# A change to a kernel

A Trainium2 kernel in raw Bass. Each change is traced through the code before it is run; then its result is given, and at the end why.

## The inputs

From the reference program:

~~~python
kernel_name = 'mk_vit_tower_d1_tok_img1024_r4_ebd50e'
~~~

The reference program's inputs, by name, type and shape:

~~~text
x: float32 [64, 3, 256, 256]
L0_tok_scharr: float32 [2, 1, 3, 3]
L0_attn_w: float32 [256]
L0_attn_u: float32 [256]
L0_attn_time_mix_k: float32 [1, 1, 256]
L0_attn_time_mix_v: float32 [1, 1, 256]
L0_attn_time_mix_r: float32 [1, 1, 256]
L0_attn_Wk: float32 [256, 256]
L0_attn_Wv: float32 [256, 256]
L0_attn_Wr: float32 [256, 256]
L0_attn_Wo: float32 [256, 256]
L0_ffn_Wg: float32 [8, 256]
L0_ffn_ln_scale: float32 [8, 256]
L0_ffn_ln_bias: float32 [8, 256]
L0_ffn_W1: float32 [8, 256, 64]
L0_ffn_b1: float32 [8, 64]
L0_ffn_W2: float32 [8, 64, 256]
L0_ffn_b2: float32 [8, 256]
~~~

## The kernel

This version passes the check below. Parts that the changes do not touch are left out, as marked.

~~~python
import concourse.bass as bass
from concourse import mybir
from contextlib import ExitStack
F32 = mybir.dt.float32
F32R = mybir.dt.float32r
BF16 = mybir.dt.bfloat16
ALU = mybir.AluOpType
ACT = mybir.ActivationFunctionType
AXIS_X = mybir.AxisListType.X
GRAY_WEIGHTS = (0.2989, 0.587, 0.114)
LN_EPS = 1e-5
NEVER = -1e38
BONUS_CAP = 40.0
MASK_OUT = -float(2 ** 40)
LOAD, GRAY, EDGE, WKV, PROJ, FFN = range(6)
# ... lines 16 to 26 stand in the diff
    def is_step(self, n):
        return isinstance(self.j, int) and UNROLL * self.j + self.u == n
    def first(self):
        return self.is_step(0)
    def has(self, stage):
        return not isinstance(self.j, int) or 0 <= UNROLL * self.j + self.u - stage < self.pairs
    def has_later(self, stage):
        return self.has(stage) and (not isinstance(self.j, int) or UNROLL * self.j + self.u - stage >= FIRST)
    def buf(self, stage, n=2):
        return (self.u - stage) % n
# ... lines 37 to 42 left out
def vision_layer(nc, x, scharr, w, u, time_mix_k, time_mix_v, time_mix_r, Wk, Wv, Wr, Wo,
                 Wg, ln_scale, ln_bias, W1, b1, W2, b2, out):
    B, NCOL, T, D = x.shape
    E, _, H = W1.shape
    P = 128
    PAIRS = B // 2
    HALF = T // P
    CH = D // P
    NB = HALF * 2
    NM = E * H // P
    assert T == 256 and D == 256 and NCOL == 3 and E == 8 and E * H == 512
    assert PAIRS % UNROLL == 0 and PAIRS // UNROLL >= 2
    ROW_W, ROW_U, ROW_TM = 0, 2, (4, 6, 8)
    ROW_SCALE, ROW_BIAS, ROW_B1 = 10, 10 + E * CH, 10 + 2 * E * CH
    ROWS = ROW_B1 + NM
    ROW_TILE = 32
    TILES = T // ROW_TILE
    PITCH = D + 2
    IMAGE = (T + 2) * PITCH
    TAPS = 3 * ROW_TILE + 6
    X_DMAS = 10
    gray_dram = nc.dram_tensor("gray_dram", [2, 2, T + 2, PITCH], F32).ap()
    with ExitStack() as ctx:
        def sb(name, shape, dt=F32):
            return ctx.enter_context(nc.sbuf_tensor(name, shape, dt))
        def sem(name):
            return ctx.enter_context(nc.semaphore(name))
        planes = [sb(f"planes{i}", [P, NB, 2, D]) for i in range(2)]
        pool_turn = sb("pool_turn", [P, 1])
        rows_in = [sb(f"rows_in{i}", [P, TILES, 2, D]) for i in range(2)]
# ... lines 73 to 91 left out
        resid = [sb(f"resid{i}", [P, NB, D]) for i in range(4)]
# ... lines 93 to 95 left out
        route = sb("route", [P, NB, P], BF16)
# ... lines 97 to 107 left out
        ident = sb("ident", [P, P])
        ident_bf = sb("ident_bf", [P, P], BF16)
        taps = sb("taps", [P, 3, ROW_TILE])
        conv_w = sb("conv_w", [P, 2, ROW_TILE])
# ... lines 112 to 121 left out
        mask_rows = sb("mask_rows", [P, E * H], BF16)
# ... lines 123 to 126 left out
        eps = sb("eps", [P, 2])
        descending = sb("descending", [P, E])
        scharr_dj = sb("scharr_dj", [P, 6])
        w_raw = [t[:, h:h + 2, :] for t, h in ((gate, 0), (gate, 2), (bonus, 0), (normed2, 0))]
        wg_raw = edge[3][0:E, 0, :]
        params_raw = edge[3][0:ROWS, 1, 0:P]
        b2_raw = edge[3][:, 2, :]
# ... lines 134 to 144 stand in the diff
        BANK_HIDDEN, BANK_NORMED2, BANK_Y, BANK_NORMED = (0, 6, 7, 1), (3, 6), (0, 2), (7, 1)
        BANK_LOGITS_T, BANK_LOGITS, BANK_ROUTE = 0, 5, 2
        BANK_W, BANK_PARAMS, BANK_EXPERTS = (0, 5, 6, 6), 3, 0
        logits = bank[BANK_LOGITS][:, 0:P].rearrange("p (b e) -> p b e", b=NB)[:, :, 0:E]
        route_ps = bank[BANK_ROUTE][:, 0:256].bitcast(BF16)
# ... lines 150 to 159 stand in the diff
        s_b2_in = sem("b2_in")
        s_cleared, s_built = sem("cleared"), sem("built")
        s_dve_setup, s_act_setup, s_pe_setup = sem("dve_setup"), sem("act_setup"), sem("pe_setup")
        blue_in = [sem(f"blue_in{i}") for i in range(2)]
        s_red, s_green, s_turn = sem("red"), sem("green"), sem("turn")
        rows_loaded = [sem(f"rows_loaded{i}") for i in range(2)]
        stored = [sem(f"stored{i}") for i in range(4)]
        s_scaled = sem("scaled")
        s_edge_ps, s_abs, s_edge = sem("edge_ps"), sem("abs"), sem("edge_done")
        s_stats, s_moments, s_log_var, s_rstd = [[sem(f"{n}{i}") for i in range(2)] for n in (
            "stats", "moments", "log_var", "rstd")]
        s_shift, s_normed, s_normed_ps, s_normed_t = sem("shift"), sem("normed"), sem("normed_ps"), sem("normed_t")
        s_diff, s_mix_k, s_mix_v, s_mix_r = sem("diff"), sem("mix_k"), sem("mix_v"), sem("mix_r")
        s_k_ps, s_v_ps, s_r_ps, s_v, s_gate = sem("k_ps"), sem("v_ps"), sem("r_ps"), sem("v"), sem("gate")
        s_max, s_gap, s_fresh_arg, s_decay_arg = [sem(n) for n in (
            "max_done", "gap_done", "fresh_arg", "decay_arg")]
        s_den_state, s_den, s_fresh_v, s_num_state = [sem(n) for n in (
            "den_state_done", "den_done", "fresh_v_done", "num_state_done")]
        s_log_den, s_recip, s_gated, s_rwkv = [sem(n) for n in (
            "log_den", "recip", "gated", "rwkv_done")]
        s_wo_ps, s_resid = sem("wo_ps"), sem("resid_done")
        s_normed2, s_normed2_ps, s_normed2_t = sem("normed2_done"), sem("normed2_ps"), sem("normed2_t_done")
        s_normed2_lo = sem("normed2_lo_done")
        s_fresh = sem("fresh_done")
        s_bonus = sem("bonus_done")
        s_high_k = sem("high_k")
        s_low_k = sem("low_k")
        s_logits_ps, s_logits_t, s_logits = sem("logits_ps"), sem("logits_t_done"), sem("logits_done")
        s_best, s_hits, s_ranked, s_best_rank, s_route, s_route_ps, s_route_t = [sem(n) for n in (
            "best_done", "hits", "ranked", "best_rank_done", "route", "route_ps", "route_t")]
        s_hidden_ps, s_masked, s_hidden, s_y_ps, s_result = [sem(n) for n in (
            "hidden_ps", "masked", "hidden_done", "y_ps", "result_done")]
# ... lines 192 to 208 stand in the diff
                src = bass.AP(gray_dram.tensor, base + PITCH + dj,
                              [[PITCH, ROW_TILE], [ROW_TILE * PITCH, TILES], [1, D]])
                eng.dma_start(rows_in[buf][ROW_TILE * dj:ROW_TILE * (dj + 1), :, i, :], src
                              ).then_inc(rows_loaded[buf], 16)
            for k in range(2):
                src = bass.AP(gray_dram.tensor, base + k * (ROW_TILE + 1) * PITCH,
                              [[1, 3], [ROW_TILE * PITCH, TILES], [1, D]])
                first = 3 * ROW_TILE + 3 * k
# ... lines 217 to 222 stand in the diff
                    setup_before[i]()
                step(Step(0, i, PAIRS))
            for i in range(UNROLL):
                if UNROLL + i in setup_before:
                    setup_before[UNROLL + i]()
                step(Step(1, i, PAIRS))
            with eng.Fori(2, PAIRS // UNROLL) as j:
                for i in range(UNROLL):
                    step(Step(j, i, PAIRS))
            for i in range(FFN):
                step(Step(PAIRS // UNROLL, i, PAIRS))
        block = ctx.enter_context(nc.Block())
        @block.sync
        def _(sp):
            def load_plane(plane, j, c, buf):
                first = j * (UNROLL * 2) + 2 * c
                for half in range(HALF):
                    src = x[bass.ds(first, 2), plane, half * P:(half + 1) * P, :]
                    sp.dma_start(planes[buf][:, 2 * half:2 * half + 2, plane, :], src.rearrange("n p w -> p n w")
                                 ).then_inc(planes_in[buf], 16)
            def load_blue(j, c, buf):
                for half in range(HALF):
# ... lines 245 to 265 stand in the diff
                sp.dma_start(wg_raw, Wg).then_inc(s_wg_in, 16)
                sp.dma_start(w2_sb[:, :, :], W2.rearrange("e h d -> (e h) d").rearrange("(m p) d -> p m d", p=P)
                             ).then_inc(s_w2_in, 16)
            def step(at):
# ... lines 270 to 277 stand in the diff
                    wait(sp, rows_loaded[b], at.dma_count(LOAD, X_DMAS, back=2))
                    load_blue(at.j, at.u, b)
                if at.has_later(GRAY):
                    b = at.buf(GRAY)
# ... lines 282 to 287 stand in the diff
                    b = at.buf(FFN, 4)
                    for half in range(HALF):
                        wait(sp, s_result, at.count(FFN, 2, half + 1))
# ... lines 291 to 335 stand in the diff
            for t in (fresh, decay):
                pool.memset(t[:, :, 0:1], 0.0)
            for e in range(E):
# ... lines 339 to 348 stand in the diff
                b = at.buf(GRAY)
                wait(pool, s_turn, at.count(GRAY, 2, 0, back=FIRST))
                wait(pool, blue_in[b], at.dma_count(GRAY, HALF, back=FIRST))
                wait(pool, s_scaled, at.count(GRAY, 2, 2, back=FIRST))
                pool.tensor_tensor(pool_turn[:, :], pool_turn[:, :], pool_turn[:, :], ALU.add).then_inc(s_turn, 1)
                for half in range(HALF):
                    pool.dma_start(gray_rows(b, half), planes[b][:, 2 * half:2 * half + 2, 0, :], accum_op=ALU.add
                                   ).then_inc(s_red, 16)
                wait(pool, s_turn, at.count(GRAY, 2, 1, back=FIRST))
                wait(pool, s_red, at.count(GRAY, 16 * HALF, 16 * HALF, back=FIRST))
                pool.tensor_tensor(pool_turn[:, :], pool_turn[:, :], pool_turn[:, :], ALU.add).then_inc(s_turn, 1)
                for half in range(HALF):
                    pool.dma_start(gray_rows(b, half), planes[b][:, 2 * half:2 * half + 2, 1, :], accum_op=ALU.add
                                   ).then_inc(s_green, 16)
            run_steps(pool, step)
        @block.vector
        def _(dve):
            own = [0]
            def done(ins):
# ... lines 368 to 406 stand in the diff
                dve.tensor_scalar(cap_less_u[:, :], params[:, ROW_U:ROW_U + CH], -1.0, BONUS_CAP,
                                  ALU.mult, ALU.add)
                dve.wait_ge(s_pe_setup, PE_PROJECTIONS)
                for i in range(3):
                    scale_weights(i, 1.0)
                dve.wait_ge(s_act_setup, 1)
                done(dve.tensor_scalar(neg_exp_w[:, :], exp_w[:, :], -1.0, None, ALU.mult))
                assert own[0] == SETUP_PROJECTIONS
            def scale_weights(i, scale):
                done(dve.tensor_scalar(w_t[i][:, :, :].rearrange("p a d -> p (a d)"), bank[BANK_W[i]][:, :],
                                       scale, None, ALU.mult))
                if i in SPLIT:
# ... lines 419 to 424 stand in the diff
                    done(dve.tensor_tensor(w1_scaled[:, ct, :].rearrange("p (e h) -> p e h", e=E),
                                           w1_raw[:, ct, :].rearrange("p (e h) -> p e h", e=E),
                                           cols.unsqueeze(2).to_broadcast([P, E, H]), ALU.mult))
                done(dve.tensor_copy(w1_hi[:, :, :], w1_scaled))
                done(dve.tensor_tensor(w1_lo[:, :, :], w1_scaled, w1_hi[:, :, :].bitcast(F32), ALU.subtract))
# ... lines 430 to 435 stand in the diff
                    for i in range(2):
                        rows = slice(64 * i, 64 * i + 64)
                        col = m * E + 2 * m + i
                        ins = dve.tensor_tensor(b1_full[rows, m:m + 1], b1_ps[rows, col:col + 1],
                                                params[rows, ROW_B1 + m:ROW_B1 + m + 1], ALU.add)
                done(ins)
                dve.wait_ge(s_b2_in, 48)
                b2_high = b2_parts[:, :]
                done(dve.tensor_copy(b2_mid, b2_raw))
                done(dve.tensor_tensor(b2_rest, b2_raw, b2_mid, ALU.subtract))
                done(dve.tensor_copy(b2_high[0:E, :], b2_mid[0:E, :]))
# ... lines 447 to 451 left out
            def edge_sum(half, at):
                if not at.has(EDGE):
                    return
                if half == 0:
                    wait(dve, s_abs, at.count(EDGE, 4, 2))
                elif half == 1:
                    wait(dve, s_abs, at.count(EDGE, 4, 4))
                hh = edge[at.buf(EDGE, 4)][:, 2 * half:2 * half + 2, :].rearrange("p i w -> p (i w)")
                dve.tensor_tensor(hh, hh, abs_a[:, half, :], ALU.add).then_inc(s_edge, 1)
            def edge_stats(at):
                if not at.has(EDGE):
                    return
                wait(dve, s_edge, at.count(EDGE, 2, 2))
# ... lines 465 to 480 left out
            def edge_shift(at):
                if not at.has(EDGE):
                    return
                wait(dve, s_rstd[0], at.count(EDGE, 1, 1))
                dve.scalar_tensor_tensor(out=neg_shift[:, :], in0=moments[0][:, :, 0], scalar=-1.0,
                                         in1=rstd[0][:, :], op0=ALU.mult, op1=ALU.mult).then_inc(s_shift, 1)
            def step_difference(at):
                if not at.has(EDGE):
                    return
                wait(dve, s_normed_t, at.count(EDGE, 2, 2))
                dve.tensor_tensor(step_diff[:, :, :], normed_t[:, :, 1:T + 1], normed_t[:, :, 0:T],
                                  ALU.subtract).then_inc(s_diff, 1)
            def mix(i, stage, mix_done, at):
# ... lines 494 to 497 left out
                for ct in range(CH):
                    seg = slice(2 * ct, 2 * ct + 2)
                    ins = dve.scalar_tensor_tensor(
# ... lines 501 to 520 left out
            def gap_of(ct, at):
# ... lines 522 to 524 left out
                dve.tensor_tensor(gap[:, 2 * ct:2 * ct + 2, :], pair_view(bank[BANK_K[ct]]),
                                  max_state[:, 2 * ct:2 * ct + 2, 0:T], ALU.subtract).then_inc(s_gap, 1)
            def den_scan(at):
# ... lines 528 to 530 left out
                dve.tensor_tensor_scan(flat(den_state), flat(decay), flat(fresh), 0.0,
                                       ALU.mult, ALU.add).then_inc(s_den_state, 1)
            def fresh_values(at):
                if not at.has(WKV):
                    return
                dve.tensor_tensor(fresh[:, :, 1:T + 1], fresh[:, :, 1:T + 1], v_sb[:, :, :],
                                  ALU.mult).then_inc(s_fresh_v, 1)
            def denominator(at):
# ... lines 539 to 542 left out
                dve.tensor_tensor(den[:, :, :], bonus[:, :, :], den_state[:, :, 0:T], ALU.add).then_inc(s_den, 1)
            def num_scan(at):
# ... lines 545 to 547 left out
                dve.tensor_tensor_scan(flat(num_state), flat(decay), flat(fresh), 0.0,
                                       ALU.mult, ALU.add).then_inc(s_num_state, 1)
# ... lines 550 to 560 left out
            def gate_numerator(at):
                if not at.has(WKV):
                    return
                dve.scalar_tensor_tensor(out=bonus[:, :, :], in0=gate[:, :, :], scalar=1.0, in1=bonus[:, :, :],
                                         op0=ALU.add, op1=ALU.mult).then_inc(s_gated, 1)
            def gated_wkv(at):
# ... lines 567 to 570 left out
                dve.tensor_tensor(rwkv[:, :, :], bonus[:, :, :], den[:, :, :], ALU.mult).then_inc(s_rwkv, 1)
            def residual(half, at):
# ... lines 573 to 576 left out
                if half == 0:
                    wait(dve, stored[b], at.dma_count(PROJ, HALF, n=4, back=4))
                dve.tensor_tensor(resid[b][:, 2 * half:2 * half + 2, :], pair_view(bank[BANK_WO[half]]),
                                  edge[b][:, 2 * half:2 * half + 2, :], ALU.add).then_inc(s_resid, 1)
# ... lines 581 to 606 left out
            def rank_hits(at):
# ... lines 608 to 610 left out
                dve.tensor_tensor(rank[:, :, :], rank[:, :, :], descending[:, :].unsqueeze(1).to_broadcast([P, NB, E]),
                                  ALU.mult).then_inc(s_ranked, 1)
# ... lines 613 to 625 left out
            def result(half, at):
# ... lines 627 to 629 left out
                total = resid[at.buf(FFN, 4)][:, 2 * half:2 * half + 2, :]
                dve.tensor_tensor(total, pair_view(bank[BANK_Y[half]]), total, ALU.add).then_inc(s_result, 1)
            def step(at):
# ... lines 633 to 650 left out
                if at.has(EDGE):
                    wait(dve, s_stats[0], at.count(EDGE, 1, 1))
# ... lines 653 to 666 left out
                mix(0, EDGE, s_mix_k, at)
                mix(1, EDGE, s_mix_v, at)
                result(1, at)
                low_part(0, EDGE, s_low_k, at)
                best_logit(at)
                gate_numerator(at)
                best_hits(at)
# ... lines 674 to 685 stand in the diff
                              allow_slow_non_contiguous=True).then_inc(s_scharr_dj_in, 16)
            for k in range(2):
# ... lines 688 to 714 stand in the diff
                act.wait_ge(s_dve_setup, SETUP_PARAMS)
                act.activation(exp_w[:, :], params[:, ROW_W:ROW_W + CH], ACT.Exp).then_inc(s_act_setup, 1)
            def log_denominator(at):
                if not at.has(PROJ):
                    return
# ... lines 720 to 726 left out
            def absolute(n, at):
                if not at.has(EDGE):
                    return
                wait(act, s_edge_ps, at.count(EDGE, 4, n + 1))
                half, c = divmod(n, 2)
                total = edge[at.buf(EDGE, 4)][:, 2 * half:2 * half + 2, :].rearrange("p i w -> p (i w)")
                act.activation((abs_a[:, half, :], total)[c], bank[BANK_EDGE[n]][:, :], ACT.Abs).then_inc(s_abs, 1)
            def scaled(c, at):
# ... lines 735 to 737 left out
                if c == 0:
                    wait(act, planes_in[b], at.dma_count(GRAY, 2 * HALF, back=FIRST))
                act.activation(planes[b][:, :, c, :], planes[b][:, :, c, :], ACT.Copy,
                               scale=GRAY_WEIGHTS[c] / GRAY_WEIGHTS[2]).then_inc(s_scaled, 1)
            def copy_v(ct, at):
# ... lines 743 to 746 left out
                act.activation(v_sb[:, 2 * ct:2 * ct + 2, :], pair_view(bank[BANK_V[ct]]), ACT.Copy).then_inc(s_v, 1)
# ... lines 748 to 767 left out
            def fresh_of(at):
# ... lines 769 to 771 left out
                act.activation(fresh[:, :, 1:T + 1], fresh[:, :, 1:T + 1], ACT.Exp, scale=-1.0).then_inc(s_fresh, 1)
# ... lines 773 to 785 left out
            def reciprocal_std(i, stage, at):
# ... lines 787 to 792 left out
                act.activation(log_var[i][:, :], moments[i][:, :, 1], ACT.Ln, bias=eps[:, i:i + 1],
                               scale=1.0 if i == 0 else 1.0 + LN_EPS).then_inc(s_log_var[i], 1)
# ... lines 795 to 816 left out
            def normalise(at):
                if not at.has(EDGE):
                    return
                wait(act, s_shift, at.count(EDGE, 1, 1))
# ... lines 821 to 834 left out
            def copy_normed(ct, at):
                if not at.has(EDGE):
                    return
                wait(act, s_normed_ps, at.count(EDGE, 2, ct + 1))
# ... lines 839 to 846 left out
            def copy_logits(at):
# ... lines 848 to 850 left out
                act.activation(logits_t[:, :], bank[BANK_LOGITS_T][:, 0:P], ACT.Copy).then_inc(s_logits_t, 1)
            def step(at):
# ... lines 853 to 883 left out
                gate_of(1, at)
                copy_normed2(0, at)
                copy_normed(0, at)
                copy_normed(1, at)
                copy_normed2_high(1, at)
# ... lines 889 to 896 stand in the diff
        @block.tensor
        def _(pe):
            def transposed_weights(i):
                for ct in range(CH):
                    for dt in range(CH):
# ... lines 902 to 908 stand in the diff
                pe.wait_ge(s_cleared, CLEARED_IDENT)
                pe.wait_ge(s_params_in, 16 * 8)
                pe.transpose(params_ps, params_raw, ident[0:ROWS, 0:ROWS]).then_inc(s_pe_setup, 1)
                pe.wait_ge(s_w_in, 48)
                for i in range(3):
                    ins = transposed_weights(i)
                ins.then_inc(s_pe_setup, 1)
            def before_projections():
                pe.wait_ge(s_dve_setup, SETUP_PROJECTIONS)
            def experts_ready(at):
                if at.is_step(PROJ):
                    pe.wait_ge(s_dve_setup, SETUP_ALL)
            def setup_experts(at):
                if not at.is_step(WKV):
# ... lines 923 to 926 left out
                for ct in range(CH):
                    pe.transpose(wg_ps[:, ct * E:(ct + 1) * E], wg_raw[:, ct * P:(ct + 1) * P], ident[0:E, 0:E])
                pe.wait_ge(s_w1_in, 32)
                for m in range(NM):
                    for ct in range(CH):
# ... lines 932 to 940 stand in the diff
                if n == 0:
                    wait(pe, rows_loaded[at.buf(EDGE)], at.dma_count(EDGE, X_DMAS))
                    wait(pe, s_normed_t, at.count(EDGE, 2, 2, back=1))
# ... lines 944 to 953 stand in the diff
                if i in SPLIT:
                    products = [(w_hi[i], part_hi[i]), (w_lo[i], part_hi[i]), (w_hi[i], part_lo[i])]
                for kt in range(CH):
                    for n, (weights, part) in enumerate(products):
                        ins = pe.matmul(ps[:, :], weights[:, kt, ct * P:(ct + 1) * P],
# ... lines 959 to 1019 left out
            def mask_out(at):
# ... lines 1021 to 1023 left out
                for m in range(NM):
                    rows = slice(32 * m, 32 * (m + 1))
# ... lines 1026 to 1035 left out
            def transpose_normed2(ct, at):
# ... lines 1037 to 1043 left out
                transposed(normed2, bank[BANK_NORMED2[ct]], ct).then_inc(s_normed2_ps, 1)
            def transpose_normed(ct, at):
                if not at.has(EDGE):
                    return
                if ct == 0:
                    wait(pe, s_normed, at.count(EDGE, 1, 1))
                transposed(normed, bank[BANK_NORMED[ct]], ct).then_inc(s_normed_ps, 1)
# ... lines 1051 to 1063 left out
            def transpose_logits(at):
# ... lines 1065 to 1067 left out
                pe.transpose(bank[BANK_LOGITS][:, 0:P], logits_t[:, :], ident[:, :]).then_inc(s_logits, 1)
            def second_layer(half, at):
# ... lines 1070 to 1075 left out
                for i in range(2):
                    ps = bank[BANK_Y[half]][:, i * D:(i + 1) * D]
                    rows = slice(half * P, (half + 1) * P)
# ... lines 1079 to 1082 left out
            def step(at):
# ... lines 1084 to 1103 left out
                transpose_normed2(0, at)
                project_r(1, at)
                setup_experts(at)
                transpose_normed2(1, at)
                second_layer(0, at)
                setup_projections(at)
# ... lines 1110 to 1116 stand in the diff
_OUTS = [((64, 256, 256), 'float32')]
def kernel(**inputs):
    import numpy as _np
    import concourse.bacc as _bacc
    from concourse import mybir as _mybir
    from concourse.bass_utils import run_bass_kernel_spmd as _run
# ... lines 1123 to 1128 left out
    for i, (shape, dtype) in enumerate(_OUTS):
# ... lines 1130 to 1135 left out
~~~

## The check

Each version is built for the chip and then run in the instruction-level simulator with its race detector on. The run must end, and the outputs must be finite and agree with the reference within bounds. A version can fail by a data race, a semaphore race, a deadlock, NaN or inf, wrong values, a read of memory that it has not written, or a refusal by the build. The simulator fills memory that was never written with NaN and refuses most reads of bytes that still belong to an earlier tile.

## Change 1, to the kernel above

~~~diff
--- before.py
+++ after.py
@@ -16,11 +16,10 @@
 UNROLL = 4
 FIRST = 2
 SPLIT = (0,)
-CLEARED_B2 = 1
-SETUP_CONV, SETUP_PARAMS, SETUP_PROJECTIONS, SETUP_W1, SETUP_ALL = 5, 6, 12, 16, 26
+SETUP_FIRST, SETUP_PARAMS, SETUP_PROJECTIONS, SETUP_CONV, SETUP_W1, SETUP_ALL = 3, 4, 10, 15, 19, 29
 PE_PARAMS, PE_PROJECTIONS, PE_EXPERTS = 1, 2, 3
 MASKED = 3
-CLEARED_IDENT, CLEARED_TAPS, CLEARED_MASK = 3, 7, 17
+CLEARED_TAPS, CLEARED_IDENT, CLEARED_B2, CLEARED_ALL = 4, 6, 7, 18
 class Step:
     def __init__(self, j, u, pairs):
         self.j, self.u, self.pairs = j, u, pairs
@@ -134,11 +133,12 @@
         b2_rest = edge[3][:, 3, :]
         b2_mid = den_state[:, 0, 0:128].bitcast(BF16)
         w1_scaled = resid[0][:, :, :].rearrange("p (a b) d -> p a (b d)", a=CH)
-        first_flat = rows_in[1][:, :, :, :].rearrange("p t i w -> p (t i w)")
-        first_gray = [first_flat[:, i * NB * PITCH:(i + 1) * NB * PITCH].rearrange("p (b w) -> p b w", b=NB)
-                      for i in range(FIRST)]
-        first_blue = [resid[1 + i] for i in range(FIRST)]
-        zero_rows = first_flat[0:4, 2 * NB * PITCH:2 * NB * PITCH + PITCH]
+        late_flat = resid[3][:, :, :].rearrange("p b d -> p (b d)")
+        color_w = late_flat[:, 0:6 * ROW_TILE].rearrange("p (c j r) -> p c j r", c=2, j=3)
+        color_part = late_flat[:, 6 * ROW_TILE:12 * ROW_TILE].rearrange("p (c j r) -> p c j r", c=2, j=3)
+        scharr_all = late_flat[:, 12 * ROW_TILE:12 * ROW_TILE + 18]
+        shade = late_flat[:, 12 * ROW_TILE + 18:12 * ROW_TILE + 19]
+        zero_pairs = resid[2][0:4, :, :].rearrange("p b d -> p (b d)")[:, 0:2 * (T + 1)]
         w1_raw = hidden[:, 0:2, :, :].rearrange("p a b c -> p a (b c)")
         bank = [ctx.enter_context(nc.psum_tensor(f"bank{i}", [P, 512], F32)) for i in range(8)]
         BANK_EDGE, BANK_WO, BANK_K, BANK_V, BANK_R = (1, 7, 2, 4), (6, 2), (1, 5), (3, 4), (3, 2)
@@ -150,10 +150,8 @@
         params_ps = bank[BANK_PARAMS][:, 0:ROWS]
         wg_ps, b1_ps = bank[BANK_EXPERTS][:, 0:CH * E], bank[BANK_EXPERTS][:, 64:64 + NM * E]
         planes_in = [sem(f"planes_in{i}") for i in range(2)]
-        s_first_zeros = sem("first_zeros")
-        first_in = [[sem(f"first_in{i}{h}") for h in range(HALF)] for i in range(FIRST)]
-        s_first_mix, s_first_gray = [sem(n) for n in ("first_mix", "first_gray")]
-        first_stored = [sem(f"first_stored{i}") for i in range(FIRST)]
+        s_outside, s_shade, s_zeros, s_scharr_all_in = [sem(n) for n in ("outside", "shade", "zeros", "scharr_all_in")]
+        s_color_part = sem("color_part")
         s_params_in, s_scharr_dj_in, s_borders = sem("params_in"), sem("scharr_dj_in"), sem("borders")
         s_wo_in = sem("wo_in")
         s_w_in, s_wg_in, s_w1_in, s_w2_in = sem("w_in"), sem("wg_in"), sem("w1_in"), sem("w2_in")
@@ -192,17 +190,20 @@
         def wait(eng, semaphore, value):
             if not isinstance(value, int) or value > 0:
                 eng.wait_ge(semaphore, value)
-        def load_first(eng, i, half):
-            for plane, dst in enumerate((planes[i][:, 2 * half:2 * half + 2, 0, :],
-                                         planes[i][:, 2 * half:2 * half + 2, 1, :],
-                                         first_blue[i][:, 2 * half:2 * half + 2, :])):
-                src = x[2 * i:2 * i + 2, plane, half * P:(half + 1) * P, :]
-                eng.dma_start(dst, src.rearrange("n p w -> p n w")).then_inc(first_in[i][half], 16)
-        def store_first(eng, i, half):
-            dst = gray_dram[i, :, 1 + half * P:1 + (half + 1) * P, :].rearrange("i p w -> p i w")
-            eng.wait_ge(s_first_zeros, 1)
-            eng.wait_ge(s_first_gray, HALF * i + half + 1)
-            eng.dma_start(dst, first_gray[i][:, 2 * half:2 * half + 2, :]).then_inc(first_stored[i], 16)
+        def load_colors(eng, pair, i):
+            buf, base = pair % 2, (2 * pair + i) * NCOL * T * D
+            for color in range(NCOL):
+                src = bass.AP(x.tensor, base + color * T * D, [[D, ROW_TILE], [ROW_TILE * D, TILES], [1, D]])
+                eng.dma_start(rows_in[buf][ROW_TILE * color:ROW_TILE * (color + 1), :, i, :], src
+                              ).then_inc(rows_loaded[buf], 16)
+            if pair < 2:
+                eng.wait_ge(s_outside, 2 * pair + 2)
+            for k in range(2):
+                src = bass.AP(x.tensor, base + (ROW_TILE - 1 + k) * D,
+                              [[T * D, NCOL], [ROW_TILE * D, TILES - 1], [1, D]])
+                first = 3 * ROW_TILE + 3 * k
+                eng.dma_start(rows_in[buf][first:first + 3, 1 - k:TILES - k, i, :], src
+                              ).then_inc(rows_loaded[buf], 16)
         def load_rows(eng, buf, i):
             base = (2 * buf + i) * IMAGE
             for dj in range(3):
@@ -217,6 +218,8 @@
                 eng.dma_start(rows_in[buf][first:first + 3, :, i, :], src).then_inc(rows_loaded[buf], 16)
         def gray_rows(buf, half):
             return gray_dram[buf, :, 1 + half * P:1 + (half + 1) * P, 1:D + 1].rearrange("i p w -> p i w")
+        def pair_view(ps):
+            return ps[:, :].rearrange("p (i w) -> p i w", i=2)
         def run_steps(eng, step, setup_before={}):
             for i in range(UNROLL):
                 if i in setup_before:
@@ -245,21 +248,15 @@
                     first = j * (UNROLL * 2) + 2 * c
                     src = x[bass.ds(first, 2), 2, half * P:(half + 1) * P, :]
                     sp.dma_start(gray_rows(buf, half), src.rearrange("n p w -> p n w")).then_inc(blue_in[buf], 16)
-            load_first(sp, 0, 0)
-            load_first(sp, 1, 0)
-            store_first(sp, 0, 0)
-            sp.wait_ge(s_borders, 16)
-            sp.wait_ge(first_stored[0], 16 * HALF)
-            load_rows(sp, 0, 0)
-            store_first(sp, 1, 0)
+            load_colors(sp, 0, 0)
+            load_colors(sp, 1, 0)
             for src, dst in zip((Wk, Wv), w_raw):
                 sp.dma_start(dst, src.rearrange("(a p) c -> p a c", p=P)).then_inc(s_w_in, 16)
-            sp.wait_ge(first_stored[1], 16 * HALF)
-            load_rows(sp, 1, 0)
             def load_later_weights():
                 for ct in range(CH):
                     sp.dma_start(w1_raw[:, ct, :].rearrange("p (e h) -> p e h", e=E),
                                  W1[:, ct * P:(ct + 1) * P, :].rearrange("e p h -> p e h")).then_inc(s_w1_in, 16)
+                sp.wait_ge(s_cleared, CLEARED_B2)
                 for i in range(3):
                     sp.dma_start(b2_raw[32 * i:32 * i + E, :], b2).then_inc(s_b2_in, 16)
                 sp.dma_start(w_raw[3], Wo.rearrange("(a p) c -> p a c", p=P)).then_inc(s_wo_in, 16)
@@ -270,8 +267,6 @@
                 if at.has_later(LOAD):
                     b = at.buf(LOAD)
                     wait(sp, s_green, at.count(LOAD, 16 * HALF, 16 * HALF, back=2 + FIRST))
-                    if at.is_step(2) or at.is_step(3):
-                        sp.wait_ge(s_first_gray, HALF * (at.u - 1))
                     load_plane(0, at.j, at.u, b)
                     wait(sp, s_edge_ps, at.count(LOAD, 4, 4, back=3))
                     load_plane(1, at.j, at.u, b)
@@ -282,6 +277,8 @@
                     wait(sp, s_green, at.count(GRAY, 16 * HALF, 16 * HALF, back=FIRST))
                     if not at.has(LOAD):
                         wait(sp, s_edge_ps, at.count(GRAY, 4, 4, back=2))
+                    if at.is_step(FIRST + GRAY):
+                        sp.wait_ge(s_borders, 32)
                     for i in range(2):
                         load_rows(sp, b, i)
                 if at.has(FFN):
@@ -291,45 +288,28 @@
                         first = at.j * (UNROLL * 2) + 2 * (at.u - FFN)
                         dst = out[bass.ds(first, 2), half * P:(half + 1) * P, :].rearrange("n p w -> p n w")
                         sp.dma_start(dst, resid[b][:, 2 * half:2 * half + 2, :]).then_inc(stored[b], 16)
-            run_steps(sp, step, {2: load_later_weights})
+            run_steps(sp, step, {3: load_later_weights})
             for i in range(4):
                 sp.wait_ge(stored[i], 16 * HALF * PAIRS // 4)
         @block.gpsimd
         def _(pool):
-            for i in range(FIRST):
-                pool.memset(first_gray[i][:, :, 0:1], 0.0)
-                pool.memset(first_gray[i][:, :, D + 1:D + 2], 0.0)
-            pool.memset(zero_rows, 0.0).then_inc(s_first_zeros, 1)
-            pool.memset(b2_raw, 0.0).then_inc(s_cleared, 1)
-            pool.memset(ident[:, :], 0.0).then_inc(s_cleared, 1)
-            pool.wait_ge(s_cleared, 2)
-            pool.affine_select(out=ident[:, :], in_=ident[:, :], compare_op=ALU.not_equal, fill=1.0,
-                               base=0, pattern=[[-1, P]], channel_multiplier=1).then_inc(s_cleared, 1)
             pool.memset(taps[:, :, :], 0.0).then_inc(s_cleared, 1)
-            pool.wait_ge(s_cleared, 4)
+            pool.wait_ge(s_cleared, 1)
             for di in range(3):
                 for dj in range(3):
                     rows = slice(ROW_TILE * dj, ROW_TILE * (dj + 1))
                     pool.affine_select(out=taps[rows, di, :], in_=taps[rows, di, :], compare_op=ALU.not_equal,
                                        fill=1.0, base=1 - di, pattern=[[-1, ROW_TILE]], channel_multiplier=1)
             pool.memset(taps[3 * ROW_TILE:TAPS, 2, ROW_TILE - 1:ROW_TILE], 1.0).then_inc(s_cleared, 1)
-            pool.wait_ge(s_cleared, 5)
+            pool.wait_ge(s_cleared, 2)
             pool.memset(taps[3 * ROW_TILE:3 * ROW_TILE + 3, 2, ROW_TILE - 1:ROW_TILE], 0.0).then_inc(s_cleared, 1)
-            pool.wait_ge(s_cleared, 6)
+            pool.wait_ge(s_cleared, 3)
             pool.memset(taps[3 * ROW_TILE:3 * ROW_TILE + 3, 0, 0:1], 1.0).then_inc(s_cleared, 1)
             pool.wait_ge(s_cleared, CLEARED_TAPS)
-            pool.memset(mask_rows[:, :], MASK_OUT).then_inc(s_cleared, 1)
-            pool.wait_ge(s_cleared, 8)
-            for g in range(NM):
-                rows = slice(32 * g, 32 * (g + 1))
-                pool.affine_select(out=mask_rows[rows, :], in_=mask_rows[rows, :], compare_op=ALU.is_ge, fill=0.0,
-                                   base=0, pattern=[[1, E * H]], channel_multiplier=-H).then_inc(s_cleared, 1)
-                pool.wait_ge(s_cleared, 9 + 2 * g)
-                pool.affine_select(out=mask_rows[rows, :], in_=mask_rows[rows, :], compare_op=ALU.is_ge, fill=0.0,
-                                   base=H - 1, pattern=[[-1, E * H]], channel_multiplier=H).then_inc(s_cleared, 1)
-                pool.wait_ge(s_cleared, 10 + 2 * g)
-            pool.tensor_scalar(mask_rows[:, :], mask_rows[:, :], -1.0, MASK_OUT, ALU.mult, ALU.add
-                               ).then_inc(s_cleared, 1)
+            pool.memset(ident[:, :], 0.0).then_inc(s_cleared, 1)
+            pool.wait_ge(s_cleared, 5)
+            pool.affine_select(out=ident[:, :], in_=ident[:, :], compare_op=ALU.not_equal, fill=1.0,
+                               base=0, pattern=[[-1, P]], channel_multiplier=1).then_inc(s_cleared, 1)
             pool.memset(pool_turn[:, :], 0.0)
             pool.memset(normed_t[:, :, 0:1], 0.0)
             pool.memset(max_state[:, :, 0:1], NEVER)
@@ -339,10 +319,23 @@
                 pool.memset(descending[:, e:e + 1], float(E - e))
             pool.memset(cap[:, :], BONUS_CAP)
             pool.memset(eps[:, 0:1], LN_EPS)
-            pool.memset(eps[:, 1:2], LN_EPS * LN_EPS)
+            pool.memset(eps[:, 1:2], LN_EPS * LN_EPS).then_inc(s_built, 1)
+            pool.memset(b2_raw, 0.0).then_inc(s_cleared, 1)
+            pool.memset(mask_rows[:, :], MASK_OUT).then_inc(s_cleared, 1)
+            pool.wait_ge(s_cleared, CLEARED_B2 + 1)
+            for g in range(NM):
+                rows = slice(32 * g, 32 * (g + 1))
+                pool.affine_select(out=mask_rows[rows, :], in_=mask_rows[rows, :], compare_op=ALU.is_ge, fill=0.0,
+                                   base=0, pattern=[[1, E * H]], channel_multiplier=-H).then_inc(s_cleared, 1)
+                pool.wait_ge(s_cleared, CLEARED_B2 + 2 + 2 * g)
+                pool.affine_select(out=mask_rows[rows, :], in_=mask_rows[rows, :], compare_op=ALU.is_ge, fill=0.0,
+                                   base=H - 1, pattern=[[-1, E * H]], channel_multiplier=H).then_inc(s_cleared, 1)
+                pool.wait_ge(s_cleared, CLEARED_B2 + 3 + 2 * g)
+            pool.tensor_scalar(mask_rows[:, :], mask_rows[:, :], -1.0, MASK_OUT, ALU.mult, ALU.add
+                               ).then_inc(s_cleared, 1)
             pool.memset(b2_parts[:, :], 0.0)
             pool.memset(wg_t[:, :, :], 0.0)
-            pool.memset(route[:, :, :], 0.0).then_inc(s_built, 1)
+            pool.memset(route[:, :, :], 0.0).then_inc(s_cleared, 1)
             def step(at):
                 if not at.has_later(GRAY):
                     return
@@ -368,39 +361,52 @@
                 own[0] += 1
                 ins.then_inc(s_dve_setup, 1)
                 dve.wait_ge(s_dve_setup, own[0])
-            def first_gray_of(i):
-                for half in range(HALF):
-                    rows = slice(2 * half, 2 * half + 2)
-                    total = first_gray[i][:, rows, 1:D + 1]
-                    dve.wait_ge(first_in[i][half], 48)
-                    dve.scalar_tensor_tensor(out=total, in0=planes[i][:, rows, 0, :],
-                                             scalar=GRAY_WEIGHTS[0] / GRAY_WEIGHTS[2], in1=first_blue[i][:, rows, :],
-                                             op0=ALU.mult, op1=ALU.add).then_inc(s_first_mix, 1)
-                    dve.wait_ge(s_first_mix, HALF * i + half + 1)
-                    dve.scalar_tensor_tensor(out=total, in0=planes[i][:, rows, 1, :],
-                                             scalar=GRAY_WEIGHTS[1] / GRAY_WEIGHTS[2], in1=total,
-                                             op0=ALU.mult, op1=ALU.add).then_inc(s_first_gray, 1)
-            first_gray_of(0)
-            dve.wait_ge(s_scharr_dj_in, 80)
+            for b in range(2):
+                dve.memset(rows_in[b][3 * ROW_TILE:TAPS, 0, :, :], 0.0).then_inc(s_outside, 1)
+                dve.memset(rows_in[b][3 * ROW_TILE:TAPS, TILES - 1, :, :], 0.0).then_inc(s_outside, 1)
+            dve.memset(zero_pairs, 0.0).then_inc(s_zeros, 1)
+            for color in range(NCOL):
+                dve.memset(shade[ROW_TILE * color:ROW_TILE * (color + 1), :], GRAY_WEIGHTS[color])
+            for n in range(6):
+                dve.memset(shade[3 * ROW_TILE:TAPS - n, :], GRAY_WEIGHTS[2 - n % 3]).then_inc(s_shade, 1)
+                dve.wait_ge(s_shade, n + 1)
+            dve.wait_ge(s_scharr_all_in, 16)
+            done(dve.tensor_scalar(scharr_all[0:TAPS, :], scharr_all[0:TAPS, :], shade[0:TAPS, :], 0.5,
+                                   ALU.mult, ALU.mult))
             dve.wait_ge(s_cleared, CLEARED_TAPS)
-            done(dve.tensor_scalar(scharr_dj[0:TAPS, :], scharr_dj[0:TAPS, :], 0.5 * GRAY_WEIGHTS[2], None, ALU.mult))
             for di in range(3):
                 for c in range(2):
-                    weight = scharr_dj[0:TAPS, 3 * c + di:3 * c + di + 1]
-                    if di == 0:
-                        ins = dve.tensor_scalar(conv_w[0:TAPS, c, :], taps[0:TAPS, di, :], weight, None, ALU.mult)
-                    else:
-                        ins = dve.scalar_tensor_tensor(out=conv_w[0:TAPS, c, :], in0=taps[0:TAPS, di, :],
-                                                       scalar=weight, in1=conv_w[0:TAPS, c, :],
-                                                       op0=ALU.mult, op1=ALU.add)
-                done(ins)
-            first_gray_of(1)
-            dve.wait_ge(s_built, 1)
-            done(dve.tensor_copy(ident_bf[:, :], ident[:, :]))
-            assert own[0] == SETUP_CONV
+                    weights = scharr_all[0:TAPS, 9 * c + 3 * di:9 * c + 3 * di + 3]
+                    ins = dve.tensor_tensor((color_w if di == 0 else color_part)[0:TAPS, c, :, :],
+                                            taps[0:TAPS, di, :].unsqueeze(1).to_broadcast([TAPS, 3, ROW_TILE]),
+                                            weights.unsqueeze(2).to_broadcast([TAPS, 3, ROW_TILE]), ALU.mult)
+                if di > 0:
+                    ins.then_inc(s_color_part, 1)
+                    dve.wait_ge(s_color_part, di)
+                    done(dve.tensor_tensor(color_w[0:TAPS, :, :, :], color_w[0:TAPS, :, :, :],
+                                           color_part[0:TAPS, :, :, :], ALU.add))
+            assert own[0] == SETUP_FIRST
+            def setup_conv():
+                dve.wait_ge(s_scharr_dj_in, 80)
+                done(dve.tensor_scalar(scharr_dj[0:TAPS, :], scharr_dj[0:TAPS, :], 0.5 * GRAY_WEIGHTS[2], None,
+                                       ALU.mult))
+                for di in range(3):
+                    for c in range(2):
+                        weight = scharr_dj[0:TAPS, 3 * c + di:3 * c + di + 1]
+                        if di == 0:
+                            ins = dve.tensor_scalar(conv_w[0:TAPS, c, :], taps[0:TAPS, di, :], weight, None, ALU.mult)
+                        else:
+                            ins = dve.scalar_tensor_tensor(out=conv_w[0:TAPS, c, :], in0=taps[0:TAPS, di, :],
+                                                           scalar=weight, in1=conv_w[0:TAPS, c, :],
+                                                           op0=ALU.mult, op1=ALU.add)
+                    done(ins)
+                dve.wait_ge(s_cleared, CLEARED_IDENT)
+                done(dve.tensor_copy(ident_bf[:, :], ident[:, :]))
+                assert own[0] == SETUP_CONV
             def setup_projections(at):
                 if not at.is_step(EDGE):
                     return
+                dve.wait_ge(s_built, 1)
                 dve.wait_ge(s_pe_setup, PE_PARAMS)
                 done(dve.tensor_copy(params[:, :], params_ps))
                 assert own[0] == SETUP_PARAMS
@@ -419,6 +425,7 @@
                     done(dve.tensor_copy(w_hi[i][:, :, :], w_t[i][:, :, :]))
                     done(dve.tensor_tensor(w_lo[i][:, :, :], w_t[i][:, :, :], w_hi[i][:, :, :].bitcast(F32), ALU.subtract))
             def setup_first_layer():
+                setup_conv()
                 dve.wait_ge(s_w1_in, 32)
                 for ct in range(CH):
                     cols = params[:, ROW_SCALE + ct:ROW_BIAS:CH]
@@ -430,6 +437,7 @@
                 assert own[0] == SETUP_W1
             def setup_rest():
                 dve.wait_ge(s_pe_setup, PE_EXPERTS)
+                dve.wait_ge(s_cleared, CLEARED_ALL)
                 scale_weights(3, 0.5)
                 done(dve.tensor_copy(wg_t[:, :, 0:E], wg_ps.rearrange("p (c e) -> p c e", c=CH)))
                 for m in range(NM):
@@ -674,12 +682,22 @@
                 normed2_low(1, at)
             def flat(t):
                 return t[:, :, :].rearrange("p s t -> p (s t)")
-            def pair_view(ps):
-                return ps[:, :].rearrange("p (i w) -> p i w", i=2)
             run_steps(dve, step, {3: setup_first_layer, 4: setup_rest})
         @block.scalar
         def _(act):
-            load_first(act, 0, 1)
+            act.dma_start(scharr_all[0:TAPS, :], bass.AP(scharr.tensor, 0, [[0, TAPS], [1, 18]])
+                          ).then_inc(s_scharr_all_in, 16)
+            load_colors(act, 0, 1)
+            load_colors(act, 1, 1)
+            rows = [(ROW_W, w.rearrange("(r c) -> r c", c=P)), (ROW_U, u.rearrange("(r c) -> r c", c=P))]
+            rows += [(r, t.rearrange("a b (r c) -> (a b r) c", c=P))
+                     for r, t in zip(ROW_TM, (time_mix_k, time_mix_v, time_mix_r))]
+            rows += [(ROW_SCALE, ln_scale.rearrange("e (r c) -> (e r) c", c=P)),
+                     (ROW_BIAS, ln_bias.rearrange("e (r c) -> (e r) c", c=P)),
+                     (ROW_B1, b1.rearrange("e h -> (e h)").rearrange("(r c) -> r c", c=P))]
+            for r, src in rows:
+                act.dma_start(params_raw[r:r + src.shape[0], :], src).then_inc(s_params_in, 16)
+            act.dma_start(w_raw[2], Wr.rearrange("(a p) c -> p a c", p=P)).then_inc(s_w_in, 16)
             for dj in range(3):
                 act.dma_start(scharr_dj[ROW_TILE * dj:ROW_TILE * (dj + 1), :],
                               bass.AP(scharr.tensor, dj, [[0, ROW_TILE], [3, 6], [1, 1]]),
@@ -688,27 +706,12 @@
                 act.dma_start(scharr_dj[3 * ROW_TILE + 3 * k:3 * ROW_TILE + 3 * k + 3, :],
                               bass.AP(scharr.tensor, 0, [[1, 3], [3, 6], [1, 1]]),
                               allow_slow_non_contiguous=True).then_inc(s_scharr_dj_in, 16)
-            load_first(act, 1, 1)
-            act.wait_ge(s_first_zeros, 1)
-            act.dma_start(bass.AP(gray_dram.tensor, 0, [[IMAGE, 4], [(T + 1) * PITCH, 2], [1, PITCH]]),
-                          zero_rows.unsqueeze(1).to_broadcast([4, 2, PITCH])).then_inc(s_borders, 16)
-            store_first(act, 0, 1)
-            act.wait_ge(s_borders, 16)
-            act.wait_ge(first_stored[0], 16 * HALF)
-            load_rows(act, 0, 1)
-            store_first(act, 1, 1)
-            rows = [(ROW_W, w.rearrange("(r c) -> r c", c=P)), (ROW_U, u.rearrange("(r c) -> r c", c=P))]
-            rows += [(r, t.rearrange("a b (r c) -> (a b r) c", c=P))
-                     for r, t in zip(ROW_TM, (time_mix_k, time_mix_v, time_mix_r))]
-            rows += [(ROW_SCALE, ln_scale.rearrange("e (r c) -> (e r) c", c=P)),
-                     (ROW_BIAS, ln_bias.rearrange("e (r c) -> (e r) c", c=P)),
-                     (ROW_B1, b1.rearrange("e h -> (e h)").rearrange("(r c) -> r c", c=P))]
-            act.wait_ge(s_cleared, CLEARED_B2)
-            for r, src in rows:
-                act.dma_start(params_raw[r:r + src.shape[0], :], src).then_inc(s_params_in, 16)
-            act.dma_start(w_raw[2], Wr.rearrange("(a p) c -> p a c", p=P)).then_inc(s_w_in, 16)
-            act.wait_ge(first_stored[1], 16 * HALF)
-            load_rows(act, 1, 1)
+            act.wait_ge(s_zeros, 1)
+            act.dma_start(bass.AP(gray_dram.tensor, 0, [[IMAGE, 4], [(T + 1) * PITCH + 1, 2], [1, T + 1]]),
+                          zero_pairs[:, 0:T + 1].unsqueeze(1).to_broadcast([4, 2, T + 1])).then_inc(s_borders, 16)
+            act.dma_start(bass.AP(gray_dram.tensor, D + 1, [[IMAGE, 4], [PITCH, T + 1], [1, 2]]),
+                          zero_pairs.rearrange("p (t k) -> p t k", k=2),
+                          allow_slow_non_contiguous=True).then_inc(s_borders, 16)
             def decay_rate(at):
                 if not at.is_step(EDGE):
                     return
@@ -889,8 +892,6 @@
                 if at.has(WKV):
                     act.preload_act_table_set("natural_log_exp_and_others")
                 copy_normed2(1, at)
-            def pair_view(ps):
-                return ps[:, :].rearrange("p (i w) -> p i w", i=2)
             act.wait_ge(s_built, 1)
             run_steps(act, step, {3: lambda: act.wait_ge(s_dve_setup, SETUP_PROJECTIONS),
                                   5: lambda: act.wait_ge(s_dve_setup, SETUP_ALL)})
@@ -902,7 +903,7 @@
                         ins = pe.transpose(bank[BANK_W[i]][:, ct * D + dt * P:ct * D + (dt + 1) * P],
                                            w_raw[i][:, dt, ct * P:(ct + 1) * P], ident[:, :])
                 return ins
-            pe.wait_ge(s_dve_setup, SETUP_CONV)
+            pe.wait_ge(s_dve_setup, SETUP_FIRST)
             def setup_projections(at):
                 if not at.is_step(EDGE):
                     return
@@ -932,9 +933,11 @@
                         ins = pe.matmul(b1_ps[:, m * E:(m + 1) * E], w1_raw[:, ct, m * P:(m + 1) * P],
                                         params[:, ROW_BIAS + ct:ROW_B1:CH], start=(ct == 0), stop=(ct == CH - 1))
                 ins.then_inc(s_pe_setup, 1)
+            def before_gray():
+                pe.wait_ge(s_dve_setup, SETUP_CONV)
             def before_experts():
                 pe.wait_ge(s_w2_in, 16)
-                pe.wait_ge(s_cleared, CLEARED_MASK)
+                pe.wait_ge(s_cleared, CLEARED_ALL)
             def convolve(n, at):
                 if not at.has(EDGE):
                     return
@@ -944,10 +947,20 @@
                 elif n == 2:
                     wait(pe, s_result, at.count(EDGE, 2, 2, back=4))
                 half, c = divmod(n, 2)
-                for q in range(4):
-                    rows = rows_in[at.buf(EDGE)][0:TAPS, 4 * half + q, :, :].rearrange("p i w -> p (i w)")
-                    ins = pe.matmul(bank[BANK_EDGE[n]][ROW_TILE * q:ROW_TILE * (q + 1), :],
-                                    conv_w[0:TAPS, c, :], rows, start=True, stop=True)
+                rows = rows_in[at.buf(EDGE)][0:TAPS, 4 * half:4 * half + 4, :, :]
+                if at.has_later(EDGE):
+                    for q in range(4):
+                        ins = pe.matmul(bank[BANK_EDGE[n]][ROW_TILE * q:ROW_TILE * (q + 1), :],
+                                        conv_w[0:TAPS, c, :], rows[:, q, :, :].rearrange("p i w -> p (i w)"),
+                                        start=True, stop=True)
+                else:
+                    sums = pair_view(bank[BANK_EDGE[n]])
+                    for dj, to, of in ((1, 0, 0), (0, 1, 0), (2, 0, 1)):
+                        width = D - (dj != 1)
+                        for q in range(4):
+                            ins = pe.matmul(sums[ROW_TILE * q:ROW_TILE * (q + 1), :, to:to + width],
+                                            color_w[0:TAPS, c, dj, :], rows[:, q, :, of:of + width],
+                                            start=(dj == 1), stop=(dj == 2))
                 ins.then_inc(s_edge_ps, 1)
             def project(i, ct, ps, ps_done):
                 products = [(w_t[i], mixed[i])]
@@ -1110,7 +1123,7 @@
                 transpose_normed(0, at)
                 transpose_normed(1, at)
                 second_layer(1, at)
-            run_steps(pe, step, {3: before_projections, 5: before_experts})
+            run_steps(pe, step, {3: before_projections, 4: before_gray, 5: before_experts})
 _INS = ['x', 'L0_tok_scharr', 'L0_attn_w', 'L0_attn_u', 'L0_attn_time_mix_k', 'L0_attn_time_mix_v',
         'L0_attn_time_mix_r', 'L0_attn_Wk', 'L0_attn_Wv', 'L0_attn_Wr', 'L0_attn_Wo', 'L0_ffn_Wg',
         'L0_ffn_ln_scale', 'L0_ffn_ln_bias', 'L0_ffn_W1', 'L0_ffn_b1', 'L0_ffn_W2', 'L0_ffn_b2']
~~~

### Trace

1. Hunks in order.
 - Constants: `SETUP_*` and `CLEARED_*` are renumbered.
 - Aliases: `color_w`, `color_part`, `scharr_all`, `shade` lie in `resid[3]`, and `zero_pairs` in `resid[2]`. The first_* aliases go.
 - Semaphores: `s_outside`, `s_shade`, `s_zeros`, `s_scharr_all_in`, `s_color_part` replace the first_* ones.
 - `load_colors` fills `rows_in` straight from `x`. `pair_view` moves outward.
 - sp: `load_colors`, b2 wait, `s_borders` wait at step 3, later weights before step 3 instead of 2.
 - Pool: setup reordered, `s_built` earlier, `CLEARED_ALL` at the end.
 - DVE: colour weights first. `setup_conv` moves before step 3, and `setup_rest` gains a wait.
 - ACT: DMA order and two border DMAs.
 - PE: waits `SETUP_FIRST`, three-matmul convolution for pairs 0 and 1, `before_gray`, `CLEARED_ALL`.

2. Pool counts. taps memset 1, edge memsets 2, 3, 4 = `CLEARED_TAPS`. ident memset 5, select 6 = `CLEARED_IDENT`. b2 memset 7 = `CLEARED_B2`. mask memset 8, waited as 7+1. g=0 gives 9 and 10, waited as 7+2 and 7+3; g=3 gives 15 and 16. `tensor_scalar` 17, route memset 18 = `CLEARED_ALL`. All match.

3. DVE counts. Scaling `scharr_all` 1, sums for di=1,2 give 3 = `SETUP_FIRST`. The params copy gives 4. The projections previously took 6 more (6 to 12), now 4 to 10. `setup_conv` has 1+3+1 = 5, giving 15. W1 takes 4 (19) and the rest takes 10 (29). Every assert holds.

4. Does every row of `rows_in` get written before the first convolution? Colour DMAs fill partitions 32c to 32c+31, eight tiles. k=0 reads image rows 31+32t, t=0..6, into tiles 1..7, partitions 96..98: the row above. k=1 reads rows 32+32t into tiles 0..6, partitions 99..101: the row below. Tile 0 of the first and tile 7 of the second stay zero from `dve.memset(rows_in[b][3 * ROW_TILE:TAPS, ...`. Both DMA queues wait `s_outside` at 2 for pair 0 and 4 for pair 1 before these writes; the DVE increments twice per buffer. Each image has 3+2 DMAs, sp takes i=0 and ACT i=1, so 10 in all = `X_DMAS`, and 160 is reached only by full completion.

5. Weights. `shade` partitions 0..95 get the weights by colour. Then n=0..5 write 96..101, 96..100, down to 96 alone, with `GRAY_WEIGHTS[2 - n % 3]`. The last writer leaves G0,G1,G2,G0,G1,G2 on 96..101, which is the colour order of partition 96+3k+color. Each overwrite is separated by `dve.wait_ge(s_shade, n + 1)`. Starts are 0, 32, 64, 96.
 `scharr_all` column 9c+3di+dj is the same element that `scharr_dj` takes at offset dj+3(3c+di). The product carries 0.5 times the true colour weight; the old path used 0.5·G2 over a gray divided by G2. Equal.

6. Same-engine hazards in the weights: di=0 writes `color_w` with no increment. The add follows the wait for `s_color_part` at 1, put on a later instruction of the same FIFO engine. The di=2 products overwrite `color_part` only after `done` of the first add. Operands are [102,3,32] on both sides with partition start 0: legal, one quadrant.

7. Convolution arithmetic. dj=1: to 0, of 0, width 256. dj=0: output column w+1 takes input w. dj=2: output w takes w+1. `load_rows` at padded column w+dj gives input w+dj-1, the same; the missing edge columns are the zero padding. Moving size is 2x255 = 510 or 512, within a bank.

8. Do interleaved groups clear one another's bits? `start` is set for dj==1 only, and each q writes its own 32 partitions. The Trainium skill's PSUM page puts the clearing at bank × written quadrants, so q=1 leaves q=0 alone. The full-width first matmul sets all 512 columns, so both later ones add. Is column 255 never covered by `stop`? The same page says last_mm behaves as flag 0, so the sum is complete. Whether a simulator check looks at stop per column is not shown.

9. PE order. Pairs 0 and 1 run at steps 2 and 3, where `has_later(EDGE)` is false. Pair 2 at step 4 uses `conv_w`, behind `pe.wait_ge(s_dve_setup, SETUP_CONV)`. `ident` is first needed in `setup_projections`, which waits `CLEARED_IDENT` and precedes `transpose_normed`. `ident_bf` users are in left-out lines; a read after step 4's wait is safe.

10. Border DMAs. The first writes row 0 columns 0..256 and, from offset 257·258+1, row 257 columns 1..257. The second starts at column 257 of row r and runs into column 0 of row r+1, for r=0..256. Together they cover the frame once, with no overlap of interior bytes written by blue loads or accumulates. Source shapes are [4,2,257] and [4,257,2]; 514 columns are zeroed before `s_zeros`. sp waits 32 at step 3, before the first `load_rows`.

11. Are `resid` aliases reused too soon? `resid[3]` is next written by `residual` for pair 3 at step 7, far behind PE's step 3 reads. `resid[2]` is written at step 6. By then the sp border wait, pair 2's `rows_loaded`, PE and the edge chain have ordered the border reads. `resid[0]` holds `w1_scaled` and is not shared with the new aliases.

12. Reloading `rows_in[0]` for pair 2 at sp step 3: `wait(sp, s_edge_ps, at.count(LOAD, 4, 4, back=3))` is 4, so pair 0's convolutions are done. For buffer 1 at step 4 it is 8. sp waits 160 on `rows_loaded` in its LOAD part before a later load increments that semaphore again. The removed `s_first_gray` wait guarded DVE reads of `planes`, which are gone.

13. Deadlock? ACT issues `scharr_all` before its `s_outside` wait, and DVE does its memsets before waiting for that DMA. sp step 2 waits only for `rows_loaded[0]`, then loads W1, which DVE and PE need from step 3. sp waits `CLEARED_B2`, which Pool reaches without outside waits. `s_scharr_dj_in` gets 5·16 = 80, `s_params_in` 8·16, `s_w_in` 2+1 DMAs = 48. No cycle.

14. Late Pool memsets. `b2_raw` is `edge[3]` row 2, apart from `params_raw` (row 1) and `wg_raw` (row 0); sp waits 7 before loading it. `b2_parts` and `wg_t` are overwritten in `setup_rest` after 18. `mask_rows` is behind 18 on PE, and `route` is written later by DVE after that wait. `normed_t`, `eps`, `max_state` and the scan zeros precede `s_built`, awaited by ACT before its steps and by DVE in step 2; `step_difference` also hangs on ACT's `s_normed_t`.

15. Weighing: no fault found in counts, aliases, coverage or ordering. The riskiest new access is the partial-width accumulation into shared banks, closed by `start=(dj == 1)` being issued first, full width, per quadrant. The remaining doubt is a checker's view of stop on the border columns and the left-out `ident_bf` uses. The forecast is a pass.

Verdict before the run: it passes the check (chance of passing: 84 in 100).

### Result

The version passed the check. It also gave the right result on a Trainium2 chip.

## Why change 1 passed

A near version failed with a data race:

~~~text
RaceCondition: Single-core race (core 0)
WRITE(gray_dram) without proper synchronization with prior op WRITE(gray_dram) that updates borders to 16, but this WRITE only waited on borders >= 0. Both are SDMA packets (numbered per (queue, engine) ring, over the whole run, in the order their producers registered them): prior is packets on HWDGE queue of Activation (qActDynamicHW) engines 0,1,2,3 (#25 on engine 0); current is packets on HWDGE queue of Activation (qActDynamicHW) engines 0,1,2,3 (#26 on engine 0): same ring (engine 0), but no packet from #25 up to (not including) #26 carries DMB or WB, and a bit on the later packet itself o [cut]
[cut]
~~~

From that version to this one:

~~~diff
--- before.py
+++ after.py
@@ -708,6 +708,6 @@
                               allow_slow_non_contiguous=True).then_inc(s_scharr_dj_in, 16)
             act.wait_ge(s_zeros, 1)
-            act.dma_start(bass.AP(gray_dram.tensor, 0, [[IMAGE, 4], [(T + 1) * PITCH, 2], [1, PITCH]]),
-                          zero_pairs[:, 0:PITCH].unsqueeze(1).to_broadcast([4, 2, PITCH])).then_inc(s_borders, 16)
+            act.dma_start(bass.AP(gray_dram.tensor, 0, [[IMAGE, 4], [(T + 1) * PITCH + 1, 2], [1, T + 1]]),
+                          zero_pairs[:, 0:T + 1].unsqueeze(1).to_broadcast([4, 2, T + 1])).then_inc(s_borders, 16)
             act.dma_start(bass.AP(gray_dram.tensor, D + 1, [[IMAGE, 4], [PITCH, T + 1], [1, 2]]),
                           zero_pairs.rearrange("p (t k) -> p t k", k=2),
~~~

The easiest place to break was the frame of zeros that ACT writes to `gray_dram` with two DMAs and no wait between them. In this version the first uses `[[IMAGE, 4], [(T + 1) * PITCH + 1, 2], [1, T + 1]]`: row 0, columns 0 to 256, and row 257, columns 1 to 257. The second starts at `D + 1` with `[PITCH, T + 1], [1, 2]`: column 257 of rows 0 to 256 and column 0 of rows 1 to 257. The sets are disjoint and close the frame.

The near version used `[(T + 1) * PITCH, 2], [1, PITCH]`, so its first DMA wrote both rows in full. In each of the four images it shared row 0, column 257 and row 257, column 0 with the second. The message names two writes to `gray_dram` on the Activation queue, the later having waited for borders >= 0; those two elements are the likely overlap.

The rule is in the message, and the Trainium skill's DMA page agrees: one queue or engine does not order the writes of two DMAs. Between plain DMA writes to DRAM, disjoint addresses need no order. The readers are held by `sp.wait_ge(s_borders, 32)`, the full count of both DMAs, ahead of the first `load_rows`. Both near writes carry zeros, so the values would probably have been the same on a chip (not run).

The trace in hindsight. The forecast was right. Step 10 decided it: its ranges recount correctly, columns 0 to 256 and 1 to 257 against the second DMA's pairs, with no shared element, and a threshold of 32 for two DMAs. Step 15 ranked the partial-width accumulation as riskiest, while the near run shows the fault one edit away in the border DMAs. The pass settles step 8's doubt about `stop` on the edge columns. Step 9 left the `ident_bf` readers to unprinted lines, and the pass shows only that the checker finds nothing there; step 11 also relied on an edge chain that is partly left out.

To carry over. When a frame or border is written by several DMAs with no wait between them, list the first and last element of each, corners included. One issuing queue does not order overlapping writes, so make the ranges disjoint or put a completion wait between them.
